# A change to a kernel

A Trainium2 kernel in Tile. Each change is traced through the code before it is run; then its result is given, and at the end why.

## The inputs

From the reference program:

~~~python
kernel_name = 'mk_decoder_postln_d2_seqx_r4_4b9cbd'
~~~

The reference program's inputs, by name, type and shape:

~~~text
x: float32 [8, 256, 256]
ctx_768: float32 [8, 77, 192]
L0_attn_Wq: float32 [256, 256]
L0_attn_Wk: float32 [256, 256]
L0_attn_Wv: float32 [256, 512]
L0_attn_Wg: float32 [256, 512]
L0_attn_gk_w1: float32 [256, 16]
L0_attn_gk_w2: float32 [16, 256]
L0_attn_gk_b2: float32 [256]
L0_attn_g_norm_w: float32 [128]
L0_attn_Wo: float32 [512, 256]
L0_xattn_Wq: float32 [256, 256]
L0_xattn_bq: float32 [256]
L0_xattn_Wkv: float32 [512, 192]
L0_xattn_bkv: float32 [512]
L0_xattn_Wo: float32 [256, 256]
L0_xattn_bo: float32 [256]
L0_ffn_Wg: float32 [256, 8]
L0_ffn_W1: float32 [8, 256, 512]
L0_ffn_W2: float32 [8, 256, 512]
L0_ffn_W3: float32 [8, 512, 256]
L1_attn_Wq: float32 [256, 256]
L1_attn_bq: float32 [256]
L1_attn_Wk: float32 [256, 256]
L1_attn_bk: float32 [256]
L1_attn_Wv: float32 [256, 256]
L1_attn_bv: float32 [256]
L1_attn_Wo: float32 [256, 256]
L1_attn_bo: float32 [256]
L1_xattn_Wq: float32 [256, 256]
L1_xattn_bq: float32 [256]
L1_xattn_Wk: float32 [192, 256]
L1_xattn_bk: float32 [256]
L1_xattn_Wv: float32 [192, 256]
L1_xattn_bv: float32 [256]
L1_xattn_Wo: float32 [256, 256]
L1_xattn_bo: float32 [256]
L1_ffn_gate_w: float32 [8, 256]
L1_ffn_w1: float32 [8, 256, 256]
L1_ffn_b1: float32 [8, 256]
L1_ffn_w2: float32 [8, 256, 256]
L1_ffn_b2: float32 [8, 256]
~~~

## The kernel

This version passes the check below. Parts that the changes do not touch are left out, as marked.

~~~python
from contextlib import ExitStack
import numpy as np
import concourse.bass as bass
import concourse.tile as tile
from concourse import mybir
from concourse._compat import with_exitstack
from concourse.masks import make_identity
F32 = mybir.dt.float32
BF16 = mybir.dt.bfloat16
I32 = mybir.dt.int32
AF = mybir.ActivationFunctionType
ALU = mybir.AluOpType
AX = mybir.AxisListType
PSUM = bass.MemoryType.PSUM
P = 128
B, S, D = 8, 256, 256
NT = B * S
# ... lines 18 to 20 left out
H, DH = 16, 16
GH, DV = 4, 128
NE = 8
FF = 512
CAP = int(1.25 * NT / NE)
NB0 = 2 * NT // P + NE - 1
NBS = 2 * NT // P + NE // 2
NS = -(-CAP // P)
NB1 = NE * NS
EPS = 1e-5
BIG = 1e30
LEAST = 1.8048514e-35
WIDTHS = (1, 2, 4, 8, 16, 32, 64, 128)
# ... lines 34 to 36 left out
def decoder_kernel(ctx: ExitStack, tc: tile.TileContext, a, out):
    nc = tc.nc
    cpool = ctx.enter_context(tc.tile_pool(name="const", bufs=1))
    small = ctx.enter_context(tc.tile_pool(name="small", bufs=4))
    ps = ctx.enter_context(tc.tile_pool(name="ps", bufs=8, space=PSUM))
    dram = ctx.enter_context(tc.tile_pool(name="dram", bufs=1, space=bass.MemoryType.DRAM))
    def mm(dst, pairs):
        n = len(pairs)
        for i, (l, r) in enumerate(pairs):
            nc.tensor.matmul(dst, l, r, start=(i == 0), stop=(i == n - 1))
    def load(pool, name, src, shape, pattern=None, eng=None, **kw):
        t = pool.tile(shape, F32, tag=name, name=name)
        (eng or nc.sync).dma_start(out=t, in_=src.rearrange(pattern, **kw) if pattern else src)
        return t
    def load_k(pool, name, src, n, eng=None):
        return load(pool, name, src, [P, src.shape[0] // P, n], "(c p) n -> p c n", p=P, eng=eng)
    def load_192(pool, name, src, n, eng=None):
        t = pool.tile([P, 2, n], F32, tag=name, name=name)
        (eng or nc.sync).dma_start(out=t[:, 0, :], in_=src[0:P, :])
        (eng or nc.sync).dma_start(out=t[0:DC - P, 1, :], in_=src[P:DC, :])
        return t
    def load_row(pool, name, src):
        n = src.shape[0]
# ... lines 60 to 62 left out
    def load_col(pool, name, src, eng=None):
        return load(pool, name, src, [P, src.shape[0] // P], "(c p) -> p c", eng, p=P)
    ident = cpool.tile([P, P], F32, tag="ident", name="ident")
    make_identity(nc, ident)
    mhalf = cpool.tile([P, GH], F32, tag="mhalf", name="mhalf")
    nc.gpsimd.memset(mhalf, -0.5)
    ones = cpool.tile([P, P], F32, tag="ones", name="ones")
    nc.gpsimd.memset(ones, 1.0)
    x = cpool.tile([P, NC, D], F32, tag="x", name="x")
    xT = cpool.tile([P, 2, NT], F32, tag="xT", name="xT")
    def load_batch(b):
        nc.sync.dma_start(
            out=x[:, 2 * b:2 * b + 2, :],
            in_=a["x"][S * b:S * (b + 1), :].rearrange("(c p) d -> p c d", p=P),
# ... lines 77 to 81 left out
    waiting = {}
    def moments(b, y):
        st = small.tile([P, 2, 6], F32, tag="st2", name="st2")
        mv = small.tile([P, 2, 2], F32, tag="mv2", name="mv2")
        rs = small.tile([P, 2], F32, tag="rs2", name="rs2")
        nm = small.tile([P, 2], F32, tag="nm2", name="nm2")
        for c in range(2):
            nc.vector.bn_stats(st[:, c, :], y[:, c, :])
        for c in range(2):
            nc.vector.bn_aggr(mv[:, c, :], st[:, c, :])
        nc.gpsimd.tensor_scalar(rs, mv[:, :, 1], EPS, None, ALU.add)
        nc.gpsimd.tensor_tensor(rs, rs, mhalf[:, 0:2], ALU.pow)
# ... lines 94 to 99 stand in the diff
            nc.scalar.activation(
                x[:, 2 * b + c, :], y[:, c, :], AF.Identity, bias=nm[:, c:c + 1], scale=rs[:, c:c + 1]
            )
    def add_residual(b, p, res, wk):
        y = wk.tile([P, 2, D], F32, tag="y2", name="y2")
        nc.vector.tensor_tensor(y, p, res, ALU.add)
        moments(b, y)
    def keep_rate(n):
        p = ps.tile([P, 512], F32, tag="ps", name="p_none")
        for i in range(n):
            nc.tensor.matmul(p[:, 0:P], ident, ident, start=True, stop=True)
    def turn_batch(b):
        pt = ps.tile([P, 2, 2, P], F32, tag="ps", name="pt_x")
# ... lines 113 to 115 left out
        nc.scalar.copy(
            xT[:, :, S * b:S * (b + 1)], pt.rearrange("p k c t -> p k (c t)")
# ... lines 118 to 127 left out
    def alternate(first, second):
        n, m = len(first), len(second)
        r = [((k + 1) / n, 0, f) for k, f in enumerate(first)] + [((k + 1) / m, 1, f) for k, f in enumerate(second)]
        return [f for _, _, f in sorted(r, key=lambda e: e[:2])]
    def gla(late_loads):
        back = ExitStack()
        bw = back.enter_context(tc.tile_pool(name="gla_bw", bufs=1, side="right", reuse_waits="tile"))
        bk = back.enter_context(tc.tile_pool(name="gla_bk", bufs=2, side="right", reuse_waits="tile"))
        front = ExitStack()
        wp = front.enter_context(tc.tile_pool(name="gla_w", bufs=1, reuse_waits="tile"))
        gp = front.enter_context(tc.tile_pool(name="gla_g", bufs=2, reuse_waits="tile"))
        wk = front.enter_context(tc.tile_pool(name="gla_wk", bufs=2, reuse_waits="tile"))
        w1 = wp.tile([P, 2, 32], F32, tag="w1", name="w1")
        w2 = wp.tile([64, 256], F32, tag="w2", name="w2")
        one = wp.tile([64, 1], F32, tag="one", name="one")
        nc.vector.memset(w1, 0.0)
        nc.vector.memset(w2, 0.0)
        nc.vector.memset(one, 0.0)
        nc.sync.dma_start(
            out=w1[:, :, 0:16], in_=a["L0_attn_gk_w1"].rearrange("(c p) n -> p c n", p=P)
# ... lines 148 to 150 left out
        for i in range(2):
            nc.gpsimd.dma_start(out=w2[32 * i:32 * i + 16, :], in_=a["L0_attn_gk_w2"])
# ... lines 153 to 164 left out
        def kept(pool, shape, tag, value, n=2):
            r = []
            for i in range(n):
                t = pool.tile(shape, F32, tag=f"{tag}{i}", name=f"{tag}{i}")
                (nc.gpsimd if len(made) % 2 else nc.vector).memset(t, value)
                made.append(t)
                r.append(t)
            return r
# ... lines 173 to 176 left out
        qT, kT, v, gate, bT, po_, on, near_ = {}, {}, {}, {}, {}, {}, {}, {}
        def turn_in(b):
            pt = ps.tile([P, 2, 2, P], F32, tag="ps", name="pt_in")
# ... lines 180 to 186 left out
                p = ps.tile([P, 2, S], F32, tag="ps", name="p_" + name)
# ... lines 188 to 196 left out
            p = ps.tile([P, 2, S], F32, tag="ps", name="p_r")
# ... lines 198 to 203 left out
            z = ps.tile([P, 2, S], F32, tag="ps", name="p_z")
# ... lines 205 to 223 left out
        def levels(b, first, end):
            for l, w in enumerate(WIDTHS[first:end], first):
# ... lines 226 to 230 left out
                for n, d, side in (("q", qls, 1), ("k", kls, 0)):
# ... lines 232 to 234 left out
                    last = w == WIDTHS[-1]
# ... lines 236 to 253 left out
            p = ps.tile([P, 512], F32, tag="ps", name="p_v")
# ... lines 255 to 266 left out
            p = ps.tile([P, 512], F32, tag="ps", name="p_g")
# ... lines 268 to 270 left out
            p = near_[b, c] = [ps.tile([P, 2, NEAR, 32], F32, tag="ps", name="p_near") for _ in range(2)]
# ... lines 272 to 302 left out
            p = [ps.tile([P, 2, 2, P], F32, tag="ps", name="p_far") for _ in range(2)]
# ... lines 304 to 327 left out
            po = ps.tile([P, GH, DV], F32, tag="ps", name="p_o")
# ... lines 329 to 343 left out
            on[b, c] = bk.tile([P, GH, DV], F32, tag="on", name="on")
# ... lines 345 to 351 left out
            pt = ps.tile([P, GH, P], F32, tag="ps", name="pt_o")
# ... lines 353 to 356 left out
        def project(b):
            py = ps.tile([P, 2, D], F32, tag="ps", name="p_y")
# ... lines 359 to 394 left out
        def first():
            p = ps.tile([P, 512], F32, tag="ps", name="p_first")
            for i in range(4):
                nc.tensor.transpose(p[:, i * P:(i + 1) * P], ident, ident)
            t = small.tile([P, 1], F32, tag="first", name="first")
# ... lines 400 to 405 left out
        last = round_of(steps, B - 1)
# ... lines 407 to 417 left out
    class Steps:
        def __init__(self, w, mxs, wk, bk, clamp=None):
# ... lines 420 to 429 left out
            p = ps.tile([P, S], F32, tag="ps", name="p_q")
# ... lines 431 to 440 left out
        def less_max(self, b):
            mx = self.mxs[b % 2]
            p = ps.tile([P, 2, P], BF16, tag="ps", name="p_mx")
# ... lines 444 to 446 left out
            nc.scalar.copy(self.mT[b], p.rearrange("p c q -> p (c q)"))
        def shift(self, b, tiles, t, n):
            for a_ in range(2):
                for j in range(4):
                    r = slice(32 * j, 32 * j + 32)
                    nc.tensor.matmul(
                        tiles[j][0:n, a_, :], chosen[r, 2 * t + a_, 0:n], self.mT[b][r, :],
                        start=False, stop=(a_ == 1), skip_group_check=True,
                    )
        def keep(self, b, h, pv):
            if h == 0:
                self.u[b] = self.bk.tile([P, 4, S], F32, tag="u", name="u")
            nc.scalar.copy(
# ... lines 460 to 462 left out
        def divide(self, b):
            u = self.u.pop(b)
            o = self.o[b] = self.bk.tile([P, 2, H, DH], F32, tag="o", name="o")
            for c in range(2):
                pt = ps.tile([P, H, 32], F32, tag="ps", name="pt_u")
# ... lines 468 to 472 left out
                rc = small.tile([P, H], F32, tag="rc", name="rc")
                nc.vector.reciprocal(rc, pt[:, :, DH])
                nc.vector.tensor_tensor(
                    o[:, c], pt[:, :, 0:DH], rc.unsqueeze(2).broadcast_to([P, H, DH]), ALU.mult
                )
        def residual(self, b):
            if self.bo is None:
                self.y[b] = x[:, 2 * b:2 * b + 2, :]
                return
            xb = self.y[b] = self.bk.tile([P, 2, D], F32, tag="xb", name="xb")
            nc.gpsimd.tensor_tensor(
                xb, x[:, 2 * b:2 * b + 2, :], self.bo.unsqueeze(1).broadcast_to([P, 2, D]), ALU.add
            )
        def turn(self, b):
            o = self.o[b]
            pt = ps.tile([P, 2, 2, P], F32, tag="ps", name="pt_o")
# ... lines 489 to 492 left out
                    )
            oT = self.o[b] = self.bk.tile([P, 2, 2, P], F32, tag="oT", name="oT")
            nc.scalar.copy(oT.rearrange("p c k t -> p (c k t)"), pt.rearrange("p c k t -> p (c k t)"))
        def project(self, b):
            oT = self.o.pop(b)
            py = self.py[b] = ps.tile([P, 2, D], F32, tag="ps", name="p_y")
            for c in range(2):
# ... lines 500 to 505 stand in the diff
        keys = kvp.tile([P, 2, B, 2, KV], F32, tag="keys", name="keys")
        vals = kvp.tile([P, B, H, 32], F32, tag="vals", name="vals")
        nc.gpsimd.memset(vals[:, :, :, DH:32], 1.0)
        def key_part(t, four):
            p = ps.tile([P, 4, KV], F32, tag="ps", name="p_k")
            s = slice(4 * four * KV, 4 * (four + 1) * KV)
            mm(p.rearrange("p b m -> p (b m)"), [
# ... lines 513 to 515 left out
            bs = slice(4 * four, 4 * four + 4)
            nc.scalar.activation(
                keys[:, t, bs, 0, :], p, AF.Identity, bias=bk[:, t:t + 1], scale=half[:, 0:1]
            )
            nc.vector.tensor_scalar(
                keys[:, t, bs, 1, :], p, half[:, 1:2], bk[:, 2 + t:3 + t], ALU.mult, ALU.add
            )
        def value_part(b):
            p = ps.tile([P, D], F32, tag="ps", name="p_v")
            s = slice(b * KV, (b + 1) * KV)
# ... lines 526 to 537 left out
    def xattn(w, given, clamp, route, es):
        context, keys, vals = given
        wk = es.enter_context(tc.tile_pool(name="x_wk", bufs=2, reuse_waits="tile"))
        st = Steps(w, max_buffers(wk), wk, wk, clamp)
        def maxima(b, c):
            tiles = [ps.tile([P, 4, KV], F32, tag="ps", name="p_s") for _ in range(4)]
            for t in range(2):
                for j in range(4):
                    r = slice(32 * j, 32 * j + 32)
# ... lines 547 to 550 left out
            for j, p in enumerate(tiles):
                nc.vector.tensor_reduce(st.less(b)[:, c, j, :], p, AX.X, ALU.max, negate=True)
        weights = {}
        def weigh(b, t):
            tiles = [ps.tile([P, 2, S], F32, tag="ps", name="p_st") for _ in range(4)]
            for i in range(2):
                for j in range(4):
                    r = slice(32 * j, 32 * j + 32)
# ... lines 559 to 572 left out
            pv = ps.tile([P, 2, S], F32, tag="ps", name="p_pv")
# ... lines 574 to 580 left out
        if clamp is None:
            return [
# ... lines 583 to 587 left out
                (st.settle, -1),
# ... lines 589 to 594 left out
                (norm, -1),
# ... lines 596 to 605 left out
            ], [
                (st.turn, -1),
                (st.project, -1),
                (st.settle, -1),
                *route(1, 1)[0:1],
                *route(2, 1)[0:1],
                (norm, -1),
# ... lines 613 to 618 left out
        plain, give = route(3, 0)
        return [
# ... lines 621 to 623 left out
            (norm, -2),
            (weigh, 0, 0),
            (st.project, -1),
            (weigh, 0, 1),
            (clip, 0, 0),
            (maxima, 1, 0),
            (average, 0, 0),
            (clip, 0, 1),
            (maxima, 1, 1),
            (average, 0, 1),
            (st.parts, 1),
# ... lines 635 to 663 stand in the diff
        wkk, bk, wv, bv = w[2:6]
        tk = es.enter_context(tc.tile_pool(name="s_tk", bufs=2, side="right", reuse_waits="tile"))
        kvp = fs.enter_context(tc.tile_pool(name="s_kv", bufs=1, side="right", reuse_waits="tile"))
        wk = fs.enter_context(tc.tile_pool(name="s_wk", bufs=2, side="right", reuse_waits="tile"))
        st = Steps(w, max_buffers(kvp), wk, tk)
        vals = []
        for i in range(2):
            v = kvp.tile([P, 2, H, 32], F32, tag=f"vals{i}", name=f"vals{i}")
            nc.gpsimd.memset(v[:, :, :, DH:32], 1.0)
            vals.append(v)
        kTs, weights = {}, {}
        def keys(b, h):
            if h == 0:
                kTs[b] = wk.tile([P, 2, 2, S], F32, tag="kT", name="kT")
            p = ps.tile([P, S], F32, tag="ps", name="p_k")
            mm(p, [(wkk[:, dc, h * P:(h + 1) * P], xT[:, dc, S * b:S * (b + 1)]) for dc in range(2)])
            for i in range(2):
                nc.scalar.activation(
                    kTs[b][:, h, i, :], p, AF.Identity,
                    bias=bk[:, 2 * i + h:2 * i + h + 1], scale=half[:, i:i + 1],
                )
        def values(b):
            p = ps.tile([P, 2, D], F32, tag="ps", name="p_v")
# ... lines 687 to 694 left out
        def masked(c, name):
            tiles = [ps.tile([P, 2, S], F32, tag="ps", name=name) for _ in range(4)]
            o = slice((1 - c) * P, (2 - c) * P)
            for j in range(4):
                nc.tensor.matmul(
                    tiles[j][:, :, o], identb, masks[:, c, :].unsqueeze(1).broadcast_to([P, 2, P]),
                    start=True, stop=False, skip_group_check=True,
                )
            return tiles
        def maxima(b, c, t):
            tiles = masked(c, "p_s")
            for j in range(4):
                r = slice(32 * j, 32 * j + 32)
                nc.tensor.matmul(
                    tiles[j].rearrange("p a m -> p (a m)"), st.qT[b][r, t, c * P:(c + 1) * P],
                    kTs[b][r, t, :, :].rearrange("p a m -> p (a m)"),
                    start=False, stop=True, skip_group_check=True,
                )
            for j, p in enumerate(tiles):
                nc.vector.tensor_reduce(
                    st.less(b)[:, c, j, 2 * t:2 * t + 2], p, AX.X, ALU.max, negate=True
                )
        def weigh(b, t, c):
            tiles = [ps.tile([P, 2, S], F32, tag="ps", name="p_st") for _ in range(4)]
# ... lines 719 to 741 left out
            pv = ps.tile([P, 2, S], F32, tag="ps", name="p_pv")
# ... lines 743 to 780 left out
    class Route:
        def __init__(self, layer, wg, pool, work):
            self.layer, self.wg, self.pool, self.work = layer, wg, pool, work
            self.rows = dram.tile([NC, 1 if layer else 2, P, D], F32, tag="rows", name="rows")
# ... lines 785 to 800 left out
        def kept(self, shape, tag, dtype=F32):
            return self.pool.tile([P, *shape], dtype, tag=tag, name=tag)
        def temp(self, shape, tag, dtype=F32, **kw):
            return self.work.tile([P, *shape], dtype, tag=tag, name=tag, **kw)
# ... lines 805 to 818 left out
            p = ps.tile([P, 512], F32, tag="ps", name="p_l")
# ... lines 820 to 830 left out
        def rank(self, b):
# ... lines 832 to 841 left out
            shape = [P, n, NE, NE]
# ... lines 843 to 862 left out
            p = self.p[b] = ps.tile([P, 512], F32, tag="ps", name="p_rank")
# ... lines 864 to 870 left out
        def place(self, b):
# ... lines 872 to 877 left out
            if self.layer:
                far = self.temp([4, NE], "far")[:, 0:n]
                last = caps[:, 1, 0:NE].unsqueeze(1).broadcast_to([P, n, NE])
                nc.vector.tensor_tensor(far, pos, last, ALU.is_ge)
                nc.vector.scalar_tensor_tensor(far, far, 8192.0, pos, ALU.mult, ALU.add)
                pos = far
            t = self.temp([2, n, NE], f"t{n}")
            q = self.temp([2, n], f"q{n}")
            for k in range(2):
                nc.vector.tensor_tensor(t[:, k], self.m[:, k, cs, :], pos, ALU.mult)
            nc.vector.tensor_reduce(q, t, AX.X, ALU.add)
            row, blk = self.row[:, :, cs], self.blk[:, :, cs]
            bi = self.temp([2, n], f"bi{n}", I32)
# ... lines 891 to 894 left out
            if self.layer:
                oh = self.oh[b] = self.temp([2, n, P], f"oh{n}", BF16, bufs=1)
                shape = [P, 2, n, NB1]
                ob = self.temp([2, n, NB1], f"ob{n}", BF16, bufs=1)
                nc.vector.tensor_tensor(
                    ob, iota[:, 0:NB1].unsqueeze(1).unsqueeze(1).broadcast_to(shape),
                    blk.unsqueeze(3).broadcast_to(shape), ALU.is_equal,
                )
                o2 = self.ob[b] = self.temp([2, n, 2, NB1], f"o2{n}", BF16, bufs=1)
                nc.vector.tensor_scalar(o2[:, :, :, 0, :], ob, tid[:, 0:1], None, ALU.mult)
                nc.vector.tensor_tensor(
                    o2[:, :, :, 1, :], ob, turns(cs).unsqueeze(3).broadcast_to(shape), ALU.mult
# ... lines 907 to 909 left out
            shape = [P, 2, n, P]
            nc.vector.tensor_tensor(
                oh, iotab.unsqueeze(1).unsqueeze(1).broadcast_to(shape), row.unsqueeze(3).broadcast_to(shape),
                ALU.is_equal,
            )
        def enter(self, b):
            cs = self.chunks(b)
            if cs is None or not self.layer:
                return
            oh, ob = self.oh.pop(b), self.ob.pop(b)
            p = ps.tile([P, 512], F32, tag="ps", name="p_tok")
# ... lines 921 to 924 left out
            nc.vector.scalar_tensor_tensor(
                self.table, p[:, NB1:2 * NB1], float(P), self.table, ALU.mult, ALU.add
            )
            nc.vector.tensor_tensor(self.table, self.table, p[:, 0:NB1], ALU.add)
        def choose(self):
            p = ps.tile([P, 512], F32, tag="ps", name="p_cnt")
            mm(p[:, 0:NE], [(onesb, self.acc[:, NC, :])])
# ... lines 932 to 946 stand in the diff
            sa = self.temp([2, NC], "sa", BF16)
            f = self.first.unsqueeze(1).broadcast_to([P, NC, NE])
            nc.vector.tensor_tensor(own[:, 0], self.sel, f, ALU.mult)
            nc.vector.tensor_tensor(own[:, 1], self.acc[:, 0:NC, :], f, ALU.mult)
            with nc.allow_low_precision("whole numbers up to 16"):
                nc.vector.tensor_reduce(sa, own, AX.X, ALU.add)
            p = ps.tile([P, 512], F32, tag="ps", name="p_rank")
            mm(p[:, 0:NC], [(upper, sa[:, 0]), (onesb, sa[:, 1])])
            q = self.temp([NC], "q")
            blk = self.temp([NC], "blk")
            bi = self.temp([NC], "bi", I32)
            row = self.temp([NC], "row", BF16)
# ... lines 959 to 964 left out
            ob = self.temp([NC, NS], "ob", BF16)
            o2 = self.temp([NC, 2, NS], "o2", BF16)
            shape = [P, NC, NS]
            nc.vector.tensor_tensor(
                ob, iota[:, 0:NS].unsqueeze(1).broadcast_to(shape), blk.unsqueeze(2).broadcast_to(shape), ALU.is_equal
            )
            nc.vector.tensor_scalar(o2[:, :, 0, :], ob, tid[:, 0:1], None, ALU.mult)
            nc.vector.tensor_tensor(
                o2[:, :, 1, :], ob, iota[:, 1:1 + NC].unsqueeze(2).broadcast_to(shape), ALU.mult
            )
            p = ps.tile([P, 512], F32, tag="ps", name="p_tok")
            for h in range(2):
                oh = self.temp([NC // 2, P], "oh", BF16)
                shape = [P, NC // 2, P]
                nc.vector.tensor_tensor(
                    oh, iotab.unsqueeze(1).broadcast_to(shape),
                    row[:, h * (NC // 2):(h + 1) * (NC // 2)].unsqueeze(2).broadcast_to(shape), ALU.is_equal,
                )
                for c in range(NC // 2):
                    nc.tensor.matmul(
# ... lines 985 to 1001 stand in the diff
            nc.vector.tensor_tensor(w, w, self.first.unsqueeze(1).broadcast_to([P, NC, NE]), ALU.mult)
            ws = self.temp([NC], "ws")
            nc.vector.tensor_reduce(ws, w, AX.X, ALU.add)
            pt = ps.tile([P, 512], F32, tag="ps", name="pt_w")
            nc.tensor.transpose(pt[0:NC, 0:P], ws, ident)
            wT = self.temp([P], "wT")
            nc.scalar.copy(wT[0:NC, :], pt[0:NC, 0:P])
            wrows = dram.tile([NT, 1], F32, tag="wrows", name="wrows")
            nc.sync.dma_start(out=wrows.rearrange("(c p) o -> c (p o)", p=P), in_=wT[0:NC, :])
            return wrows
        def plain(self, b):
            moments(b, x[:, 2 * b:2 * b + 2, :])
        def give(self, b):
            y, rs, nm = waiting.pop(b)
            o = self.temp([2, D], "plain", bufs=2)
            for c in range(2):
                nc.scalar.activation(o[:, c, :], y[:, c, :], AF.Identity, bias=nm[:, c:c + 1], scale=rs[:, c:c + 1])
            self.given.append(nc.sync.dma_start(
                out=out[S * b:S * (b + 1), :].rearrange("(c p) d -> p c d", p=P), in_=o
            ))
    def routing(route):
        def steps(i, late):
            return [
# ... lines 1025 to 1027 left out
                [lambda b: route().plain(b), lambda b: route().give(b)],
            ][i]
        return steps
    def turns(cs):
        return iota[:, 1:1 + 2 * NC].rearrange("p (c k) -> p k c", k=2)[:, :, cs]
    def gather(out, table, index):
        nc.gpsimd.indirect_dma_start(
            out=out, out_offset=None, in_=table,
            in_offset=bass.IndirectOffsetOnAxis(ap=index, axis=0),
        )
    def scatter(table, index, rows, sent):
        s = nc.gpsimd.indirect_dma_start(
            out=table, out_offset=bass.IndirectOffsetOnAxis(ap=index, axis=0), in_=rows, in_offset=None,
        )
        for other in sent:
            tc.declare_no_dep(s.ins, other.ins, reason="no two slots go to one place")
        sent.append(s)
    def load_back(z, rows, sent):
        s = nc.sync.dma_start(out=z, in_=rows)
        for other in sent:
            tc.add_manual_dep(
                s.ins, other.ins.name,
                mybir.DependencyInfo(mybir.DependencyClass.Sync, mybir.DependencyReason.DATA),
                reason="any block may have written these rows",
            )
    def returned(ys, n):
# ... lines 1054 to 1071 left out
    def ffn0(r, w1, w2, w3, ys, dump, meanwhile):
        rows = r.rows.rearrange("c k p d -> (c k p) d")
        with ExitStack() as es:
            es.enter_context(tc.manual_schedule(engines=ORDERED - {mybir.EngineType.Pool}))
            gp = es.enter_context(tc.tile_pool(name="f_g", bufs=1, reuse_waits="tile"))
            wk = es.enter_context(tc.tile_pool(name="f_wk", bufs=3, reuse_waits="tile"))
            p = ps.tile([P, 512], F32, tag="ps", name="p_cnt")
# ... lines 1079 to 1086 left out
            before = gp.tile([P, NE, NE], F32, tag="before", name="before")
# ... lines 1088 to 1098 left out
            pt = ps.tile([P, 512], F32, tag="ps", name="p_tok")
# ... lines 1100 to 1117 left out
            tok = gp.tile([P, NB0], I32, tag="tok", name="tok")
# ... lines 1119 to 1125 left out
            be = gp.tile([P, NB0], F32, tag="be", name="be")
# ... lines 1127 to 1151 left out
                pt = ps.tile([P, 512], F32, tag="ps", name="pt_g")
# ... lines 1153 to 1156 left out
            def hidden(i):
                xg = xgs.pop(i)
                e = nc.tensor.value_load(bi[0:1, i:i + 1], min_val=0, max_val=NE - 1)
                u = ps.tile([P, FF], F32, tag="ps", name="p_u")
                v = ps.tile([P, FF], F32, tag="ps", name="p_v")
                for w, p in ((w1, u), (w2, v)):
                    for dc in range(2):
                        nc.tensor.matmul(
                            p, xg[:, dc, :], w[:, bass.ds(e * (2 * FF) + dc * FF, FF)],
# ... lines 1166 to 1171 left out
            def turn_hidden(i):
                h, e = hs.pop(i)
                pt = ps.tile([P, 512], F32, tag="ps", name="pt_h")
                for f in range(4):
                    nc.tensor.transpose(pt[:, f * P:(f + 1) * P], h[:, f * P:(f + 1) * P], ident)
                hT = wk.tile([P, 512], F32, tag="hT", name="hT")
                nc.scalar.copy(hT, pt)
                hTs[i] = hT, e
            def output(i):
                hT, e = hTs.pop(i)
                y = ps.tile([P, D], F32, tag="ps", name="p_y")
                for f in range(4):
                    nc.tensor.matmul(
                        y, hT[:, f * P:(f + 1) * P], w3[:, bass.ds(e * (4 * D) + f * D, D)],
# ... lines 1186 to 1189 left out
                scatter(ys, dst[:, i:i + 1], yo, sent)
            def blocks(first, end):
                for i in range(first - 4, end + 1):
# ... lines 1193 to 1195 left out
                    if i >= 4 and meanwhile:
                        meanwhile.pop(0)()
                    for f, n in ((fetch, i + 4), (hidden, i), (output, i - 1), (turn_hidden, i), (turn_rows, i + 2)):
                        if first <= n < end:
                            f(n)
            blocks(0, NBS)
            n = nc.values_load(used[0:1, 0:1], min_val=1, max_val=NB0)
            with tc.If(n > NBS):
                blocks(NBS, NB0)
            return wgt, sent
    def ffn1(r, b1, b2, b1r, w1, w2, ys, dump):
        rows = r.rows.rearrange("c k p d -> (c k p) d")
        with ExitStack() as es:
            es.enter_context(tc.manual_schedule(engines=ORDERED - {mybir.EngineType.Pool}))
            gp = es.enter_context(tc.tile_pool(name="m_g", bufs=1, reuse_waits="tile"))
            wk = es.enter_context(tc.tile_pool(name="m_wk", bufs=3, reuse_waits="tile"))
# ... lines 1212 to 1229 stand in the diff
                p = ps.tile([P, 2, D], F32, tag="ps", name="p_u")
                for k, b in ((0, b1r), (1, b2.rearrange("p e d -> p (e d)"))):
                    nc.tensor.matmul(
                        p[:, k, :], ones[0:1, :], b[0:1, bass.ds(e * D, D)],
# ... lines 1234 to 1239 stand in the diff
                        sums[i][:, k, :], lT[:, f, :], w[:, bass.ds(e * (2 * D) + f * D, D)],
                        start=False, stop=(f == 1), skip_group_check=True,
                    )
            def turned(t, name):
                pt = ps.tile([P, 512], F32, tag="ps", name="pt_" + name)
# ... lines 1245 to 1292 stand in the diff
                s.ins, other.ins.name,
                mybir.DependencyInfo(mybir.DependencyClass.Sync, mybir.DependencyReason.DATA),
                reason="it writes the same rows",
            )
    def all_experts(r, b1, b2, w1, w2, ys, dump, rows):
        with ExitStack() as es:
            gp = es.enter_context(tc.tile_pool(name="a_g", bufs=1, reuse_waits="tile"))
            wk = es.enter_context(tc.tile_pool(name="a_wk", bufs=3, reuse_waits="tile"))
# ... lines 1301 to 1306 left out
            src = gp.tile([P, NB1], I32, tag="src", name="src")
            dst = gp.tile([P, NB1], I32, tag="dst", name="dst")
            none = gp.tile([P, NB1], F32, tag="none", name="none")
            at = gp.tile([P, NB1], F32, tag="at", name="at")
            ch = gp.tile([P, NB1], F32, tag="ch", name="ch")
            nc.vector.tensor_scalar(at, r.table, -float(P), 0.0, ALU.add, ALU.max)
            nc.vector.tensor_scalar(ch, at, 1.0 / (2 * P), 1.0 / (4 * P) - 0.5, ALU.mult, ALU.add)
            nc.vector.tensor_copy(src, ch)
            nc.vector.tensor_copy(ch, src)
            nc.vector.scalar_tensor_tensor(at, ch, -2.0 * P, at, ALU.mult, ALU.add)
            nc.vector.tensor_scalar(none, at, float(P), -float(P), ALU.is_ge, ALU.mult)
            nc.vector.tensor_tensor(at, at, none, ALU.add)
            nc.vector.scalar_tensor_tensor(src, ch, float(P), at, ALU.mult, ALU.add)
            nc.vector.scalar_tensor_tensor(none, r.table, 0.0, dump[:, 0:NB1], ALU.is_equal, ALU.mult)
            nc.vector.scalar_tensor_tensor(dst, r.table, -float(P), none, ALU.add, ALU.add)
            wgt = gp.tile([P, 2, NC], F32, tag="wgt", name="wgt")
            nc.vector.tensor_tensor(r.lg, r.lg, r.keep.unsqueeze(1).broadcast_to([P, NC, NE]), ALU.mult)
# ... lines 1324 to 1326 left out
            nc.vector.tensor_reduce(wgt, t, AX.X, ALU.add)
            sent = []
            for e in range(NE):
                xg = wk.tile([P, 2, NS * P], F32, tag="xgT", name="xgT")
                for i in range(NS):
                    g = wk.tile([P, D], F32, tag="xg", name="xg", bufs=6)
                    gather(g, rows, src[:, NS * e + i:NS * e + i + 1])
                    pt = ps.tile([P, 512], F32, tag="ps", name="pt_g")
                    for dc in range(2):
                        nc.tensor.transpose(pt[:, dc * P:(dc + 1) * P], g[:, dc * P:(dc + 1) * P], ident)
# ... lines 1337 to 1343 stand in the diff
                    nc.scalar.activation(hT[:, f, :], u, AF.Silu, bias=b1[:, e, f:f + 1])
                for i in range(NS):
                    y = ps.tile([P, D], F32, tag="ps", name="p_y")
                    yo = wk.tile([P, D], F32, tag="yo", name="yo", bufs=6)
                    mm(y, [(hT[:, f, i * P:(i + 1) * P], w2[:, e, f, :]) for f in range(2)])
# ... lines 1349 to 1355 stand in the diff
                    m = 2 * b + c
                    for k in range(2):
                        nc.vector.scalar_tensor_tensor(
                            y[:, c, :], z[:, 2 * c + k, :], wgt[:, k, m:m + 1], y[:, c, :] if k else x[:, m, :],
# ... lines 1360 to 1367 stand in the diff
                after(r.given[-1], earlier)
    def attn_weights(pool, n, wide, eng=None):
        lk = load_192 if wide else load_k
        bq = load_col(pool, n + "bq", a[n + "_bq"], eng)
        return (
            load_k(pool, n + "wq", a[n + "_Wq"], D, eng), bq,
            lk(pool, n + "wk", a[n + "_Wk"], D, eng), load_col(pool, n + "bk", a[n + "_bk"], eng),
            lk(pool, n + "wv", a[n + "_Wv"], D, eng), load_row(pool, n + "bv", a[n + "_bv"]),
            load_k(pool, n + "wo", a[n + "_Wo"], D, eng), load_row(pool, n + "bo", a[n + "_bo"]),
# ... lines 1377 to 1385 left out
    ys = dram.tile([2 * NT + P * NB0, D], F32, tag="ys", name="ys")
    right, early = ExitStack(), ExitStack()
    with tc.tile_pool(name="x0_w", bufs=1) as xw:
        lent = {}
        def late_loads():
# ... lines 1391 to 1395 left out
            lent["b1"] = load(aw, "b1", a["L1_ffn_b1"], [P, NE, 2], "e (f p) -> p e f", p=P)
            for n, shape in (("upper", [P, P]), ("iota", [P, P]), ("tid", [P, NC]), ("dump", [P, NB0]),
                             ("half", [P, 2]), ("chosen", [P, 4])):
                lent[n] = load(aw, n, a["c_" + n], shape)
# ... lines 1400 to 1402 left out
        ctxT, tri, wg0, wg1, b1, iota, tid, dump, caps, half = (
            lent[n] for n in ("ctxT", "tri", "wg0", "wg1", "b1", "iota", "tid", "dump", "caps", "half")
# ... lines 1405 to 1407 left out
        nc.vector.tensor_copy(chosen, lent["chosen"].unsqueeze(2).broadcast_to([P, 4, P]))
# ... lines 1409 to 1412 left out
        for t, src in (
            (identb, ident), (onesb, ones), (upper, lent["upper"]), (iotab, iota), (capb[:, 0:2 * NE], caps[:, 0, :]),
# ... lines 1415 to 1434 left out
    with tc.tile_pool(name="ffn0_w", bufs=1, side="right", reuse_waits="tile") as fw:
# ... lines 1436 to 1457 left out
    with ExitStack() as es:
# ... lines 1459 to 1477 left out
        fw = right.enter_context(tc.tile_pool(name="ffn1_w", bufs=1, side="right", reuse_waits="tile"))
# ... lines 1479 to 1483 left out
        b1r = load(fw, "b1r", a["L1_ffn_b1"], [1, NE * D], "(o e) d -> o (e d)", o=1)
        b2 = fw.tile([P, NE, D], F32, tag="b2", name="b2")
# ... lines 1486 to 1517 left out
def _laid_out(inputs):
# ... lines 1519 to 1529 left out
    for n in ("L0_xattn", "L1_xattn", "L1_attn"):
# ... lines 1531 to 1533 left out
        bk = a[n + "_bk"].reshape(H, DH)
# ... lines 1535 to 1553 left out
~~~

## The check

Each version is built for the chip and then run in the instruction-level simulator with its race detector on. The run must end, and the outputs must be finite and agree with the reference within bounds. A version can fail by a data race, a semaphore race, a deadlock, NaN or inf, wrong values, a read of memory that it has not written, or a refusal by the build. The simulator fills memory that was never written with NaN and refuses most reads of bytes that still belong to an earlier tile. Tile gives a tile its slot at its first write; tiles of one tag take their slots in the order in which the code first writes them, while other ready work may be reordered; a deadlock over slots is found when the kernel is built. The race detector takes semaphore waits and drains, with what follows from them, as order. Queue order serves between TensorE's matmuls and transposes, except in the row-tile case below; on another engine it does not order a compute instruction's write after an earlier compute instruction's read, whatever the distance. It also counts as data races, when nothing orders them, two engines on one PSUM bank and 32-partition quadrant, reads included; two matmuls from different row tiles of one tiling mode into one bank and quadrant; and two Pool instructions in which different Q7 cores both read or both write the same 16 partitions, the cores being counted from each operand's start partition. A wait on an engine's compute instruction covers its earlier compute instructions. Most reads of SBUF or PSUM bytes last written under another tensor's name are refused, padding included.

## Change 1, to the kernel above

~~~diff
--- before.py
+++ after.py
@@ -94,6 +94,18 @@
         nc.gpsimd.tensor_scalar(nm, mv[:, :, 0], -1.0, None, ALU.mult)
         nc.gpsimd.tensor_tensor(nm, nm, rs, ALU.mult)
         waiting[b] = y, rs, nm
+    def statistics(y, pool, tag):
+        n = y.shape[1]
+        st = pool.tile([P, n, 6], F32, tag=tag + "st", name="st")
+        mv = pool.tile([P, n, 2], F32, tag=tag + "mv", name="mv")
+        rs = pool.tile([P, n], F32, tag=tag + "rs", name="rs")
+        for c in range(n):
+            nc.vector.bn_stats(st[:, c, :], y[:, c, :])
+        for c in range(n):
+            nc.vector.bn_aggr(mv[:, c, :], st[:, c, :])
+        nc.vector.tensor_scalar(rs, mv[:, :, 1], EPS, None, ALU.add)
+        nc.gpsimd.tensor_tensor(rs, rs, mhalf[:, 0:1].broadcast_to([P, n]), ALU.pow)
+        return mv, rs
     def norm(b):
         y, rs, nm = waiting.pop(b)
         for c in range(2):
@@ -500,6 +512,16 @@
                 mm(py[:, c, :], [(oT[:, c, dc, :], self.wo[:, dc, :]) for dc in range(2)])
         def settle(self, b):
             add_residual(b, self.py.pop(b), self.y.pop(b), self.bk)
+        def settle_now(self, b):
+            y = self.bk.tile([P, 2, D], F32, tag="y2", name="y2")
+            nc.vector.tensor_tensor(y, self.py.pop(b), self.y.pop(b), ALU.add)
+            self.y[b] = y, *statistics(y, self.bk, "n")
+        def norm_now(self, b):
+            y, mv, rs = self.y.pop(b)
+            for c in range(2):
+                nc.vector.tensor_scalar(
+                    x[:, 2 * b + c, :], y[:, c, :], mv[:, c, 0:1], rs[:, c:c + 1], ALU.subtract, ALU.mult
+                )
     def xcontext(w, ctxT, es):
         wkk, bk, wv, bv = w[2:6]
         kvp = es.enter_context(tc.tile_pool(name="x_kv", bufs=1, reuse_waits="tile"))
@@ -635,29 +657,27 @@
             (st.settle, -1),
             (turn_batch, -2),
             (store, -2),
-            (give, -4),
+            (give, -5),
             (st.residual, 0),
             (st.queries, 2, 0),
             (st.divide, 0),
             (logits, -2),
             (rank, -2),
-            (plain, -3),
+            (plain, -4),
         ], [
             (st.turn, B - 1),
             (st.project, B - 1),
-            (st.settle, B - 1),
+            (st.settle_now, B - 1),
             (norm, B - 2),
             (turn_batch, B - 2),
             (store, B - 2),
             (logits, B - 2),
-            (norm, B - 1),
+            (st.norm_now, B - 1),
             (turn_batch, B - 1),
             (store, B - 1),
-            (give, B - 4),
             (rank, B - 2),
-            (plain, B - 3),
+            (give, B - 5),
             (logits, B - 1),
-            (give, B - 3),
             (rank, B - 1),
         ]
     def self_attn(w, masks, bring, add, bias, es, fs):
@@ -932,15 +952,17 @@
             keep = self.keep = self.kept([NE], "keep")
             first = self.first = self.kept([NE], "first")
             prior = self.temp([NE, NE], "prior")
-            n = self.temp([2], "n")
-            self.n = self.kept([2], "ni", I32)
             nc.vector.tensor_scalar(keep, p[:, 0:NE], float(CAP), None, ALU.is_le)
             nc.vector.tensor_tensor(prior, tri, keep.unsqueeze(1).broadcast_to([P, NE, NE]), ALU.mult)
             nc.vector.tensor_reduce(first, prior, AX.X, ALU.add)
             nc.vector.scalar_tensor_tensor(first, first, 0.0, keep, ALU.is_equal, ALU.mult)
-            nc.vector.tensor_tensor(prior[:, 0, :], first, iota[:, 0:NE], ALU.mult)
-            nc.vector.tensor_scalar(prior[:, 1, :], keep, 1.0 / NE, None, ALU.add)
-            nc.vector.tensor_reduce(n, prior[:, 0:2, :], AX.X, ALU.add)
+        def numbers(self):
+            at = self.temp([2, NE], "number")
+            n = self.temp([2], "n")
+            self.n = self.kept([2], "ni", I32)
+            nc.vector.tensor_tensor(at[:, 0, :], self.first, iota[:, 0:NE], ALU.mult)
+            nc.vector.tensor_scalar(at[:, 1, :], self.keep, 1.0 / NE, None, ALU.add)
+            nc.vector.tensor_reduce(n, at, AX.X, ALU.add)
             nc.vector.tensor_copy(self.n, n)
         def slots(self):
             own = self.temp([2, NC, NE], "own", bufs=1)
@@ -985,17 +1007,18 @@
                         p[:, 0:2 * NS], oh[:, c, :], o2[:, h * (NC // 2) + c].rearrange("p i n -> p (i n)"),
                         start=(h + c == 0), stop=(h == 1 and c == NC // 2 - 1),
                     )
+            self.numbers()
             at = self.temp([NS], "at")
             tok = self.kept([NS], "tok", I32)
             nc.vector.tensor_scalar(at, p[:, NS:2 * NS], float(P), -float(P), ALU.mult, ALU.add)
             nc.vector.tensor_tensor(at, at, p[:, 0:NS], ALU.add)
             nc.vector.tensor_scalar(tok, at, 0.0, None, ALU.max)
-            to = self.kept([NS], "to", I32)
+            to = self.to = self.kept([NS], "to", I32)
             none = self.temp([NS], "none")
             def places():
                 nc.vector.tensor_scalar(none, at, 0.0, 4.0 * NT, ALU.is_lt, ALU.mult)
                 nc.vector.tensor_tensor(to, at, none, ALU.add)
-            return tok, to, places
+            return tok, at, places
         def weigh(self):
             w = self.temp([NC, NE], "w")
             nc.vector.tensor_tensor(w, self.lg, self.sel, ALU.mult)
@@ -1212,18 +1235,12 @@
             r.choose()
             unused = gp.tile([P, 1], F32, tag="unused", name="unused")
             nc.scalar.activation(unused, r.lg[:, NC - 1, 0:1], AF.Silu)
-            n = nc.values_load(r.n[0:1, 1:2], min_val=1, max_val=NE)
-            with tc.If(n > 2):
-                all_experts(r, b1, b2, w1, w2, ys, dump, rows)
-            tok, to, places = r.slots()
+            tok, at, places = r.slots()
             own, wts = [], []
             for i in range(NS):
                 own.append(wk.tile([P, D], F32, tag="own", name="own"))
                 gather(own[i], rows, tok[:, i:i + 1])
             wrows = r.weigh()
-            for i in range(NS):
-                wts.append(wk.tile([P, 1], F32, tag="wts", name="wts"))
-                gather(wts[i], wrows, tok[:, i:i + 1])
             e = nc.tensor.value_load(r.n[0:1, 0:1], min_val=0, max_val=NE - 1)
             sums = []
             for i in range(NS):
@@ -1234,6 +1251,36 @@
                         start=(k == 0), stop=False, skip_group_check=True,
                     )
                 sums.append(p)
+            last = slice(2 * B - 8, 2 * B)
+            mv, rs = statistics(x[:, last, :], wk, "p")
+            for i in range(NS):
+                wts.append(wk.tile([P, 1], F32, tag="wts", name="wts"))
+                gather(wts[i], wrows, tok[:, i:i + 1])
+            n = nc.values_load(r.n[0:1, 1:2], min_val=1, max_val=NE)
+            with tc.If(n > 2):
+                all_experts(r, b1, b2, w1, w2, ys, dump, rows)
+                nc.vector.memset(at, -1.0)
+                again = statistics(x[:, last, :], wk, "q")
+                nc.vector.tensor_copy(mv, again[0])
+                nc.vector.tensor_copy(rs, again[1])
+            places()
+            def give(b, eng):
+                o = wk.tile([P, 2, D], F32, tag="plain", name="plain", bufs=4)
+                for c in range(2):
+                    k = 2 * b + c - last.start
+                    if eng is nc.vector:
+                        nc.vector.tensor_scalar(
+                            o[:, c, :], x[:, 2 * b + c, :], mv[:, k, 0:1], rs[:, k:k + 1], ALU.subtract, ALU.mult
+                        )
+                        continue
+                    nm = small.tile([P, 1], F32, tag="nm1", name="nm1")
+                    nc.vector.scalar_tensor_tensor(nm, mv[:, k, 0:1], -1.0, rs[:, k:k + 1], ALU.mult, ALU.mult)
+                    nc.scalar.activation(
+                        o[:, c, :], x[:, 2 * b + c, :], AF.Identity, bias=nm[:, 0:1], scale=rs[:, k:k + 1]
+                    )
+                r.given.append(nc.sync.dma_start(
+                    out=out[S * b:S * (b + 1), :].rearrange("(c p) d -> p c d", p=P), in_=o
+                ))
             def into(k, i, lT, w):
                 for f in range(2):
                     nc.tensor.matmul(
@@ -1245,48 +1292,45 @@
                 for f in range(2):
                     nc.tensor.transpose(pt[:, f * P:(f + 1) * P], t[:, f * P:(f + 1) * P], ident)
                 tT = wk.tile([P, 2, P], F32, tag=name + "T", name=name + "T")
-                (nc.scalar.copy if name == "h" else nc.vector.tensor_copy)(
+                nc.scalar.copy(
                     tT, pt[:, 0:2 * P].rearrange("p (k t) -> p k t", k=2)
                 )
                 return tT
             f1, f2 = (w.rearrange("p e c n -> p (e c n)") for w in (w1, w2))
-            for b in range(B - 2, B):
-                r.plain(b)
             xgT = [turned(own[i], "xg") for i in range(NS)]
             hs = []
             for i in range(NS):
                 into(0, i, xgT[i], f1)
                 hs.append(wk.tile([P, D], F32, tag="h", name="h"))
                 nc.scalar.activation(hs[i], sums[i][:, 0, :], AF.Silu)
-            for b in range(B - 2, B):
-                r.give(b)
+            for b in range(B - 4, B):
+                give(b, nc.scalar if b < B - 3 else nc.vector)
             hT = [turned(hs[i], "h") for i in range(NS)]
             for i in range(NS):
                 into(1, i, hT[i], f2)
-            places()
-            ends = []
-            for i in range(NS):
-                y = wk.tile([P, D], F32, tag="y1", name="y1")
-                st = small.tile([P, 6], F32, tag="st1", name="st1")
-                mv = small.tile([P, 2], F32, tag="mv1", name="mv1")
-                rs = small.tile([P, 1], F32, tag="rs1", name="rs1")
-                nc.vector.scalar_tensor_tensor(y, sums[i][:, 1, :], wts[i][:, 0:1], own[i], ALU.mult, ALU.add)
-                nc.vector.bn_stats(st, y)
-                nc.vector.bn_aggr(mv, st)
-                nc.gpsimd.tensor_scalar(rs, mv[:, 1:2], EPS, None, ALU.add)
-                nc.gpsimd.tensor_tensor(rs, rs, mhalf[:, 0:1], ALU.pow)
-                ends.append((y, mv, rs))
-            fixed = []
-            for i, (y, mv, rs) in enumerate(ends):
-                nc.vector.tensor_scalar(y, y, mv[:, 0:1], rs, ALU.subtract, ALU.mult)
+            ends, fixed = [], []
+            def end(i):
+                y = wk.tile([P, 1, D], F32, tag="y1", name="y1")
+                nc.vector.scalar_tensor_tensor(
+                    y[:, 0, :], sums[i][:, 1, :], wts[i][:, 0:1], own[i], ALU.mult, ALU.add
+                )
+                ends.append((y, *statistics(y, small, "e")))
+            def send(i):
+                y, mv, rs = ends[i]
+                nc.vector.tensor_scalar(y[:, 0, :], y[:, 0, :], mv[:, 0, 0:1], rs, ALU.subtract, ALU.mult)
                 s = nc.gpsimd.indirect_dma_start(
-                    out=out, out_offset=bass.IndirectOffsetOnAxis(ap=to[:, i:i + 1], axis=0), in_=y, in_offset=None,
-                    bounds_check=NT - 1, oob_is_err=False,
+                    out=out, out_offset=bass.IndirectOffsetOnAxis(ap=r.to[:, i:i + 1], axis=0), in_=y[:, 0, :],
+                    in_offset=None, bounds_check=NT - 1, oob_is_err=False,
                 )
                 after(s, r.given)
                 for other in fixed:
                     tc.declare_no_dep(s.ins, other.ins, reason="no two slots have one token")
                 fixed.append(s)
+            for i in range(NS + 1):
+                if i < NS:
+                    end(i)
+                if i:
+                    send(i - 1)
     def after(s, others):
         for other in others:
             tc.add_manual_dep(
@@ -1337,7 +1381,7 @@
                     nc.vector.tensor_copy(
                         xg[:, :, i * P:(i + 1) * P], pt[:, 0:2 * P].rearrange("p (k t) -> p k t", k=2)
                     )
-                hT = wk.tile([P, 2, NS * P], F32, tag="hT", name="hT")
+                hT = wk.tile([P, 2, NS * P], F32, tag="hT", name="hT", bufs=2)
                 for f in range(2):
                     u = ps.tile([P, NS * P], F32, tag="ps", name="p_u")
                     mm(u, [(w1[:, e, dc, f * P:(f + 1) * P], xg[:, dc, :]) for dc in range(2)])
@@ -1349,7 +1393,7 @@
                     nc.vector.tensor_tensor(yo, y, b2[:, e, :], ALU.add)
                     scatter(ys, dst[:, NS * e + i:NS * e + i + 1], yo, sent)
             for b in range(B):
-                z = wk.tile([P, 4, D], F32, tag="z", name="z")
+                z = wk.tile([P, 4, D], F32, tag="z", name="z", bufs=2)
                 load_back(z, returned(ys, 2)[b], sent)
                 y = wk.tile([P, 2, D], F32, tag="yc", name="yc")
                 for c in range(2):
@@ -1360,8 +1404,7 @@
                             ALU.mult, ALU.add,
                         )
                 nc.gpsimd.tensor_copy(x[:, 2 * b:2 * b + 2, :], y)
-            nc.vector.memset(r.first, 0.0)
-            for b in range(B - 2):
+            for b in range(B - 4):
                 r.plain(b)
                 earlier = r.given[b:b + 1]
                 r.give(b)
~~~

### Trace

1. Hunks in order.
- `statistics(y, pool, tag)`: new helper, tags `tag+"st"`, `"mv"`, `"rs"`; bn ops and an add on Vector, `pow` on Pool.
- `settle_now`/`norm_now`: tags `y2`, `nst`, `nmv`, `nrs` in `self.bk`; `self.y[b]` becomes a triple.
- xattn schedule: `give` -4 to -5, `plain` -3 to -4; new tail.
- `choose` split; `numbers()` writes `self.n`, tags `number`, `n`, `ni`.
- `slots` calls `numbers()`, sets `self.to`, returns `at`.
- `ffn1`: the If moves after `slots`, the gathers and the bias matmuls; tags `pst/pmv/prs`, `qst/qmv/qrs`, `plain` bufs=4, `nm1`.
- End of `ffn1`: `end(i)`/`send(i)` staggered; `turned` always copies on Scalar.
- `all_experts`: `hT` and `z` bufs=2; memset of `r.first` gone; `range(B - 4)`.

2. Does every batch get exactly one plain output? B=8. The main list takes `residual` at 0 and the tail takes `turn` at B-1, so the last main round is 7. Round 4: `plain(0)`. Round 5: `give(0)`, then `plain(1)`. Round 7: `give(2)`, `plain(3)`. The tail has `(give, B - 5)`, which is give(3). So `r.given` holds batches 0..3 and `waiting` is empty of plain entries. `for b in range(B - 4, B): give(...)` covers 4..7. Nothing is missing or doubled.

3. Can `waiting[b]` be overwritten, or the `small` slots run out? `settle(b-1)` and `plain(b-4)` use different keys. `rs2`/`nm2` are allocated alternately by settle and plain, and each lives until the next round's norm or give, so with bufs=4 the slot wanted again belongs to a tile about two rounds old, already read. In the tail `settle_now` does not touch them. Nothing waits on a later reader.

4. `settle_now(7)`: `nc.vector.tensor_tensor(y, self.py.pop(b), self.y.pop(b), ALU.add)` has one PSUM and one SBUF input, which is legal. It takes a `y2` slot while batch 6's `y2` awaits `norm(B - 2)`; with x_wk bufs=2 the slot is batch 5's, whose norm ran in the last round. Then `self.y[b] = y, *statistics(y, self.bk, "n")`, unpacked in `norm_now`. `(y - mean) * rs` with fp32 `[P, 1]` pointers is the normalisation. `(st.norm_now, B - 1)` stands before `(turn_batch, B - 1)`, so x is new when turned.

5. `statistics` shapes: for `x[:, last, :]`, last = 8..15, n=8, st [P,8,6], mv [P,8,2], rs [P,8]. `mv[:, :, 1]` is [P,8]. `mhalf[:, 0:1].broadcast_to([P, n])` reads a column filled by the early memset. Pool sees only SBUF operands, starting at partition 0, so cores match partitions. With n=1, rs is [P,1]. All bytes are written before they are read.

6. Is `r.n` written before its loads? `slots` calls `self.numbers()`; both rows of `at` [2,NE] are written, reduced to [P,2], and copied to `self.n`. The `value_load` and `values_load` come later in `ffn1`. `self.first` and `self.keep` come from `choose`, which ran before. No reader of `r.n` precedes it in the printed lines.

7. Branch not taken. NT=2048, CAP=320, NS=3. A used slot has `at` = token; an unused one has 0·128-128 = -128. `places` gives -128+8192 = 8064 > NT-1, dropped by `bounds_check`. `tok` clamps to 0, so the gathers stay in bounds.

8. Branch taken. Formerly `r.first` was zeroed so that the later slots vanished; that memset is gone, and slots and weights are now computed before the branch. Does a stale token still get written over? `nc.vector.memset(at, -1.0)` stands before `places()`: `to` = -1+8192 = 8191 for all three slots, all dropped. Batches 0..3 are given again with `earlier = r.given[b:b+1]`, b=0..3, the right entries while the list grows from 4 to 8. Batches 4..7: `again = statistics(x[:, last, :], wk, "q")` follows the Pool copies into x, and is copied into `mv` and `rs` of equal shape. Later gives read updated x with updated statistics.

9. Does the branch spoil anything live across it? `r.lg` is multiplied by `r.keep` inside, but `r.weigh()` was done earlier. `own` and `wts` are m_wk tiles, three each with bufs=3. `at` stays live in the work pool; the printed temps written between are `w`, `ws`, `wT`, `plain`, none of tag `at`. `e` sits in a TensorE register; `all_experts` prints only static indices.

10. PSUM across the branch: three `sums` banks stay open. Their bias matmuls set the written bits: k=0 with start, k=1 without start into cleared columns. The Trainium skill's PSUM page says a first matmul clears bits only over its own 2 KiB bank and quadrants; other `ps` tiles are in other banks, so `into(..., start=False)` still adds. Of eight banks five remain; `pt_g`, `p_u` and `p_y` are each consumed before the next few, so no slot cycle forms.

11. `give` indices: b=4 gives k=0,1; b=7 gives k=6,7, within 8. `plain` has bufs=4 for four tiles. Only b=4 goes to Scalar: `nm` = mean·(-1)·rs, then Identity with scale rs and bias nm, equal to the Vector form. Vector computes `nm` before the later batches and waits on nothing from Scalar that depends on it.

12. Tile-written orders: `mv` and `at` are overwritten by Vector after Vector reads, `rs` after Pool's `pow`. Would these be unordered write-after-read pairs? They are ordinary tile accesses in Tile's history, which tracks WAR and emits the wait; no `declare_no_dep` touches them.

13. DRAM: batches 4..7 and the scatters overlap in `out`. `after(s, r.given)` runs in `send`, after all gives have appended, so every scatter waits on all plain stores, those inside the If included. `declare_no_dep` among scatters holds, since the slots carry distinct tokens or are dropped.

14. End loop: i=0 `end(0)`; i=1 `end(1)`, `send(0)`; i=3 `send(2)`. `y1` has bufs=3, `small` has 4. `y[:, 0, :]` is [P,256] for the indirect DMA, as before. `r.to` is written by `places()` before.

15. Space: `plain` adds 4·2048 = 8192 B and the p/q tags about 1.7 KiB; one `hT` less saves 3072 and one `z` less saves 4096. Net growth is under 3 KiB; the left-out pools prevent a total, so this stays a small residual risk. Two `hT` suffice, as each expert consumes its own; two `z` likewise.

16. Weighing: no certain fault was found. The riskiest new access is the in-branch rewrite of `at`, `mv` and `rs` followed by reads outside; it is closed by `places()` and `give` standing after the If, with Tile tracking those tiles. SBUF space and unseen scheduling remain. The forecast is that the version should pass.

Verdict before the run: it passes the check (chance of passing: 78 in 100).

### Result

The version deadlocked.

~~~text
DeadlockException: Deadlock detected!
Tile p_rank_12125 (needed by I-12116, BassTileConditionalBlock from kernel.py::1260) is waiting for a slot of tag 'ps' of pool 'ps' (bufs=8); only 3 of that tag's slots are held (by p_u_12060, p_u_12063, p_u_12066), but this control-flow block can't start until as many are free as its body uses.
If the tiles on a line above must be live at the same time, raise bufs= for their tag or give some of them another tag.
  line 1593, in kernel: with tile.TileContext(nc) as tc:
~~~

## Trying a fix

Step 10 counted the three held banks but freed the rest one by one. The message names a conditional block at line 1260, which is `with tc.If(n > 2):`; its three holders `p_u` are the `sums` tiles. A control-flow block is scheduled whole and starts only when as many slots of tag `ps` are free as its body uses. For each of NE = 8 experts the body writes NS = 3 `pt_g`, 2 `p_u` and 3 `p_y`, or 64 tiles that rotate over all 8 slots, so 5 free ones are too few. The `sums` are last used by `into` and `end`, after the block, so they never free. The change moved the If behind their bias matmuls. `p_rank` likely comes from a left-out line of `all_experts`. One repair is to open `sums` after the block; `bufs=` cannot grow in PSUM's 8 banks, and moving the matmuls leaves slots, gathers and statistics ahead of the If.

~~~diff
--- before.py
+++ after.py
@@ -1242,14 +1242,4 @@
                 gather(own[i], rows, tok[:, i:i + 1])
             wrows = r.weigh()
-            e = nc.tensor.value_load(r.n[0:1, 0:1], min_val=0, max_val=NE - 1)
-            sums = []
-            for i in range(NS):
-                p = ps.tile([P, 2, D], F32, tag="ps", name="p_u")
-                for k, b in ((0, b1r), (1, b2.rearrange("p e d -> p (e d)"))):
-                    nc.tensor.matmul(
-                        p[:, k, :], ones[0:1, :], b[0:1, bass.ds(e * D, D)],
-                        start=(k == 0), stop=False, skip_group_check=True,
-                    )
-                sums.append(p)
             last = slice(2 * B - 8, 2 * B)
             mv, rs = statistics(x[:, last, :], wk, "p")
@@ -1264,4 +1254,14 @@
                 nc.vector.tensor_copy(mv, again[0])
                 nc.vector.tensor_copy(rs, again[1])
+            e = nc.tensor.value_load(r.n[0:1, 0:1], min_val=0, max_val=NE - 1)
+            sums = []
+            for i in range(NS):
+                p = ps.tile([P, 2, D], F32, tag="ps", name="p_u")
+                for k, b in ((0, b1r), (1, b2.rearrange("p e d -> p (e d)"))):
+                    nc.tensor.matmul(
+                        p[:, k, :], ones[0:1, :], b[0:1, bass.ds(e * D, D)],
+                        start=(k == 0), stop=False, skip_group_check=True,
+                    )
+                sums.append(p)
             places()
             def give(b, eng):
~~~

At the If no printed `ps` tile is live any more: `p_rank`, `p_tok` and `pt_w` are read before it, so all 8 slots can come free. Afterwards `sums` holds 3 and the transposes use the other 5, as in the passing kernel. `r.n` is a kept tile that the body does not print a write to, so `e` is still right. What remains is a temporary held across the block, such as `at`, whose tag a left-out body line may use, and the SBUF total. Chance of passing: 77 in 100.

The patched version passed the check.

The run confirms that the deadlock is gone and that the tag of `at` and the SBUF total did no harm; it was not run on a chip. The patch cures the fault. It gives up only the change's early `value_load` and bias matmuls, which now stand after the block. The left-out origin of `p_rank` was a guess that the pass does not settle, and no run isolates the body's share of slots.

## Why change 1 failed

The deciding rule comes from Tile, and the message states it: a conditional block is scheduled as one unit, so its slots must be free before it starts. The holders cannot release first, since their last reads need the `turned` tiles, of the same tag and written after the block. Before the change the block stood ahead of `r.slots()` and `sums`, which protected these lines.

On a chip. The build stops while the instructions are being ordered, so no program exists and nothing reaches a chip.

The trace in hindsight. Step 10 went wrong. It saw the three open banks and still concluded: "Of eight banks five remain; `pt_g`, `p_u` and `p_y` are each consumed before the next few, so no slot cycle forms." That assumes a body which draws its slots one at a time, as straight-line code does.

Counting `for i in range(NS)` with NS=3 and `for f in range(2)` already gives eight `ps` tiles for one expert, against five free slots. The last read, `sums[i][:, 1, :]` in `end(i)`, stands after the block. The diff printed both the moved `with tc.If(n > 2):` and that read, so this was the place to count.

Step 16 then ranked the rewrites of `at`, `mv` and `rs` as riskiest and left the slot count out. The sizes that step 15 names recount correctly: 8192 + 1728 - 7168 = 2752 bytes, and the patched version fitted.

To carry over. Wherever tiles that the body does not use stay live across a Tile control-flow block, add the slots they hold per tag to those that the body uses, as one lump, and compare with `bufs`. Count the body's tiles only up to `bufs`: the 64 printed tiles of this body fit once no slot was held across it. A body that recycles its tiles one by one still needs its slots free before the block starts.
